# A change to a kernel

A Trainium2 kernel in raw Bass. Each change is traced through the code before it is run; then its result is given, and at the end why.

## The inputs

The reference program's inputs, by name, type and shape:

~~~text
L0_attn_hidden_states: float32 [2, 512, 256]
L0_attn_Wq: float32 [256, 2048]
L0_attn_Wk: float32 [256, 2048]
L0_attn_Wv: float32 [256, 2048]
L0_attn_Wo: float32 [2048, 256]
L0_attn_bo: float32 [256]
L0_ffn_router_w: float32 [256, 8]
L0_ffn_gate_w: float32 [8, 256, 256]
L0_ffn_up_w: float32 [8, 256, 256]
L0_ffn_down_w: float32 [8, 256, 256]
L0_ffn_shared_gate_w: float32 [256, 256]
L0_ffn_shared_up_w: float32 [256, 256]
L0_ffn_shared_down_w: float32 [256, 256]
L1_attn_Wqkv: float32 [256, 384]
L1_attn_bqkv: float32 [384]
L1_attn_Wo: float32 [256, 256]
L1_attn_bo: float32 [256]
L1_ffn_router_w: float32 [256, 8]
L1_ffn_gate_w: float32 [8, 256, 256]
L1_ffn_up_w: float32 [8, 256, 256]
L1_ffn_down_w: float32 [8, 256, 256]
L1_ffn_shared_gate_w: float32 [256, 256]
L1_ffn_shared_up_w: float32 [256, 256]
L1_ffn_shared_down_w: float32 [256, 256]
~~~

## The kernel

This version passes the check below. Parts that the changes do not touch are left out, as marked.

~~~python
from contextlib import ExitStack
import concourse.bass as bass
from concourse import mybir
F32 = mybir.dt.float32
F32R = mybir.dt.float32r
BF16 = mybir.dt.bfloat16
I32 = mybir.dt.int32
U32 = mybir.dt.uint32
ALU = mybir.AluOpType
ACT = mybir.ActivationFunctionType
AX = mybir.AxisListType
P = 128
B, S, D = 2, 512, 256
NT = B * S // P
TB = S // P
KC = D // P
EPS = 1e-5
BLOCKS = 4
INNER = 2048
SL = 512
NS = INNER // SL
CH = SL // P
HC = 64
NORMS = SL // HC
E, F = 8, 256
FC = F // P
NR = NT + E - 1
# ... lines 28 to 33 stand in the diff
    return u if u < NSF else u - NR
NQ, NKV, HD = 32, 8, 8
GH = NQ // NKV
QKV = HD * (NQ + 2 * NKV)
KEND = HD * (NQ + NKV)
HW = 32
NKT = B * NKV // GH
Q_AT, K_AT, LO_AT = (0, 1), (0, 2), (2, 1)
MAXAT, MAXN = 3 * HD, 3
VW = 32
NG = B * NKV
SCALE = float(1.0 / HD ** 0.5)
def build(nc, a, out):
    ctx = ExitStack()
    with ctx:
        def sem(name):
            return ctx.enter_context(nc.semaphore(name))
        def at(name, shape, dt, where):
            n = 1
            for d in shape[1:]:
                n *= d
            size = n * (2 if dt == BF16 else 4)
            t = nc.alloc_sbuf_tensor_at(name, shape, dt, offset=where[0])
            where[0] += (size + 31) // 32 * 32
            assert where[0] <= LIMIT, (name, where[0], LIMIT, here[0])
            return t
        base = nc.sbuf_base
        LIMIT = nc.sbuf_usable_end
        ctx.enter_context(nc.sbuf_tensor("arena", [P, (LIMIT - base - 256) // 4], F32))
        here = [(base + 31) // 32 * 32]
        x = at("x", [P, NT, D], F32, here)
        in_xn = [here[0]]
        xn_id = at("xn_id", [P, NT, D + 2], F32, here)
        xn = xn_id[:, :, 0:D]
        in_xT = [here[0]]
        xT = at("xT", [P, KC, B * S], F32, here)
        in_y, l1_in_y = [here[0]], [here[0]]
        y = at("y", [P, NT, D], F32, here)
        ident = at("ident", [P, P], F32, here)
        ones = at("ones", [P, P], F32, here)
        onesb = at("onesb", [P, P], BF16, here)
        below = at("below", [P, P], BF16, here)
        same_head = at("same_head", [P, P], F32, here)
        pick_r = at("pick_r", [P, CH, P], F32R, here)
        pick_q = at("pick_q", [P, NORMS, TB], F32, here)
        pick_row = at("pick_row", [P, NORMS], F32, here)
        lo_rows4 = at("lo_rows4", [P, TB], F32, here)
        lo_rows = at("lo_rows", [P, 1], F32, here)
        lo_sign = at("lo_sign", [P, 1], F32, here)
# ... lines 83 to 89 stand in the diff
        stat = at("stat", [P, NT, 6], F32, here)
        mv = at("mv", [P, NT, 2], F32, here)
        var = [at(f"var{i}", [P, NT], F32, here) for i in range(2)]
        nmean = [at(f"nmean{i}", [P, NT], F32, here) for i in range(2)]
        rstd = [at(f"rstd{i}", [P, NT], F32, here) for i in range(2)]
        shift = [at(f"shift{i}", [P, NT], F32, here) for i in range(2)]
        bo0 = at("bo0", [P, D], F32, here)
        bo1 = at("bo1", [P, D], F32, here)
        zeros = at("zeros", [P, D], F32, here)
        router = [at(f"router{l}", [P, KC, 32], F32, here) for l in range(2)]
        shared_gu = at("shared_gu", [P, KC, 2 * F], F32, here)
        shared_d = at("shared_d", [P, FC, D], F32, here)
        l0 = [here[0]]
        xT_hi = at("xT_hi", [P, KC, B * S], F32R, in_xT)
        xT_lo = at("xT_lo", [P, KC, B * S], F32R, in_y)
        xn_hi = at("xn_hi", [P, NT, D], F32R, l0)
        xn_lo = at("xn_lo", [P, NT, D], F32R, l0)
        wk_f, wq_f, wv_f = (at(n, [P, KC, SL], F32, l0) for n in ("wk_f", "wq_f", "wv_f"))
        wo_f = at("wo_f", [P, CH, D], F32, l0)
        wk_hi, wk_lo, wq_hi, wq_lo = (at(n, [P, KC, SL], F32R, l0) for n in ("wk_hi", "wk_lo", "wq_hi", "wq_lo"))
        k_hi = [at(f"k_hi{b}", [P, TB, SL], F32R, l0) for b in range(B)]
# ... lines 111 to 118 left out
        ksum = [at(f"ksum{b}", [P, SL], F32, w) for b, w in enumerate((in_xn, l0))]
        ksum_t = at("ksum_t", [P, 2, SL], F32, l0)
        nk = [at(f"nk{b}", [P, CH * 34], F32, in_xn) for b in range(B)]
        rec = at("rec", [P, P], F32, in_xn)
        rec_hi = at("rec_hi", [P, P], F32R, in_xn)
        rec_sgn = at("rec_sgn", [P, P], F32, in_xn)
        rec2 = [at(f"rec2_{b}", [P, SL], F32R, w) for b, w in enumerate((in_xn, l0))]
        me = [here[0]]
# ... lines 127 to 132 stand in the diff
        sg = [at(f"sg{i}", [P, F], F32, me) for i in range(2)]
# ... lines 134 to 141 stand in the diff
        hot = at("hot", [P, NT, E], BF16, me)
        last_max = at("last_max", [P, NT], F32, me)
        cnt = at("cnt", [P, E], F32, me)
# ... lines 145 to 158 stand in the diff
        kT = [at(f"kT{n}", [P, S], F32R, l1) for n in range(NKT)]
        l1[0] = max(l1[0], me[0])
        qs = [at(f"qs{b}", [P, TB, NQ, HW], F32, l1) for b in range(B)]
        ks = [at(f"ks{b}", [P, TB, NKV, HW], F32, l1) for b in range(B)]
        vals = at("vals", [P, NT, NKV, VW], F32, l1)
        bqkv, bqkv_in = (at(n, [P, QKV], F32, l1) for n in ("bqkv", "bqkv_in"))
        wqkv_in = at("wqkv_in", [P, KC, QKV], F32, l1)
        wqkv = at("wqkv", [P, KC, QKV], F32, l1)
        wo1 = at("wo1", [P, KC, D], F32, l1)
        mx = [at(f"mx{i}", [P, TB, GH], F32, l1) for i in range(2)]
        mr = [at(f"mr{i}", [P, TB, GH], F32, l1) for i in range(2)]
        mp = at("mp", [P, MAXN, TB * GH], BF16, l1)
        dn = at("dn", [P, TB, GH], F32, l1)
        qT1 = [at(f"qT1_{i}", [P, S], F32R, l1_in_y) for i in range(2)]
# ... lines 173 to 180 stand in the diff
        const_casts = sem("const_casts")
        zeroed = sem("zeroed")
        var_ready, rstd_ready = ([sem(f"{n}_{of}") for of in "xy"] for n in ("var_ready", "rstd_ready"))
# ... lines 184 to 186 left out
        numbered = sem("numbered")
# ... lines 188 to 191 left out
        w_hi_ready, w_lo_ready = ({n: sem(f"w_{p}_{n}") for n in "kq"} for p in ("hi", "lo"))
        split_hi, split_lo, xT_lo_ready = sem("split_hi"), sem("split_lo"), sem("xT_lo_ready")
        product = sem("product")
# ... lines 195 to 200 left out
        y_ready = sem("y_ready")
        pool_chain = sem("pool_chain")
        def per_layer(name):
            return [sem(f"{name}{l}") for l in range(2)]
# ... lines 205 to 211 stand in the diff
        xg_loaded = [[sem(f"xg_loaded{l}_{i}") for i in range(NXG)] for l in range(2)]
        xgT_made, xgT_ready = per_layer("xgT_made"), per_layer("xgT_ready")
        gu_made, silu_ready, h_ready = per_layer("gu_made"), per_layer("silu_ready"), per_layer("h_ready")
        hT_made, hT_ready = per_layer("hT_made"), per_layer("hT_ready")
        d_made, yr_ready = per_layer("d_made"), per_layer("yr_ready")
# ... lines 217 to 252 left out
        def made(s, n):
            return PRODUCTS.index((s, n)) + 1
# ... lines 255 to 261 left out
        def load(eng, dst, src, s):
            return eng.dma_start(dst, src).then_inc(s, 16)
        def sync_program(sp):
# ... lines 265 to 268 left out
            rows = a["L0_attn_Wo"].rearrange("(j p) n -> p j n", p=P)
            stage = {"k": wk_f, "q": wq_f, "v": wv_f, "o": wo_f}
            for s in range(NS):
                if s:
                    sp.wait_ge(w_hi_ready["k"], s)
                    sp.wait_ge(w_lo_ready["k"], s)
                load(sp, stage["k"][:], cols["k"][:, :, s * SL:(s + 1) * SL], w_loaded["k"])
                if s:
                    sp.wait_ge(w_hi_ready["q"], s)
                    sp.wait_ge(w_lo_ready["q"], s)
                load(sp, stage["q"][:], cols["q"][:, :, s * SL:(s + 1) * SL], w_loaded["q"])
                if s:
                    sp.wait_ge(product, made(s - 1, ("KV", 1, 0)))
                load(sp, stage["v"][:], cols["v"][:, :, s * SL:(s + 1) * SL], w_loaded["v"])
                if s:
# ... lines 284 to 289 stand in the diff
            for t in range(NT):
                sp.wait_ge(x_summed, (BLOCKS - 1) * NT + t + 1)
                sp.dma_start(out.rearrange("b (t p) d -> p (b t) d", p=P)[:, t, :], x[:, t, :]).then_inc(stored, 16)
            sp.wait_ge(stored, 16 * NT)
        def small_loads(sp):
            for dst, name in ((bo0, "L0_attn_bo"), (bo1, "L1_attn_bo")):
                load(sp, dst[:], a[name].partition_broadcast(P), small_loaded)
# ... lines 297 to 307 stand in the diff
            if l:
                sp.wait_ge(gu_made[0], NU)
                sp.wait_ge(d_made[0], NU)
            for i, n in enumerate(("gate", "up")):
                load(sp, shared_gu[:, :, i * F:(i + 1) * F], a[f"{pre}shared_{n}_w"].rearrange("(c p) f -> p c f", p=P),
# ... lines 313 to 331 stand in the diff
                load(sp, wqkv_in[:], a["L1_attn_Wqkv"].rearrange("(c p) n -> p c n", p=P), l1_loaded)
                load(sp, bqkv_in[:], a["L1_attn_bqkv"].partition_broadcast(P), l1_loaded)
# ... lines 334 to 343 stand in the diff
            def link(ins):
                count[0] += 1
                ins.then_inc(pool_chain, 1)
                pool.wait_ge(pool_chain, count[0])
            def weight_lo(n, s):
                full, hi, lo = {"k": (wk_f, wk_hi, wk_lo), "q": (wq_f, wq_hi, wq_lo)}[n]
                if s:
# ... lines 351 to 357 stand in the diff
            g.affine_select(out=ident[:], in_=ident[:], compare_op=ALU.not_equal, fill=1.0, base=0,
                            pattern=[[-1, P]], channel_multiplier=1).then_inc(consts, 1)
            tables(pool, link)
# ... lines 361 to 373 left out
        def tables(pool, link):
            g = nc.gpsimd
            link(g.memset(below[:], 1.0))
            g.affine_select(out=below[:], in_=below[:], compare_op=ALU.is_gt, fill=0.0, base=0,
                            pattern=[[1, P]], channel_multiplier=-1).then_inc(consts, 1)
            link(g.memset(up_to[:], 1.0))
            g.affine_select(out=up_to[:], in_=up_to[:], compare_op=ALU.is_ge, fill=0.0, base=0,
                            pattern=[[1, E], [-1, E]], channel_multiplier=0).then_inc(consts, 1)
            kw = dict(channel_multiplier=0, allow_small_or_imprecise_dtypes=True)
# ... lines 383 to 389 stand in the diff
                g.memset(router[l][:], 0.0).then_inc(consts, 1)
            for zero in (kv[0], kv[1], rec2[1]):
                g.memset(zero[:].bitcast(F32), 0.0).then_inc(rec_zeroed, 1)
        def pool_rstd(pool, of, p, half):
            sl = slice(half * TB, (half + 1) * TB)
            n = 2 * p + half
            pool.wait_ge(consts, 3)
            pool.wait_ge(var_ready[of], 2 * (n + 1))
            nc.gpsimd.tensor_tensor(rstd[of][:, sl], var[of][:, sl], mhalf[:, sl], ALU.pow).then_inc(rstd_ready[of], 1)
            pool.wait_ge(rstd_ready[of], 2 * n + 1)
            nc.gpsimd.tensor_tensor(shift[of][:, sl], nmean[of][:, sl], rstd[of][:, sl],
                                    ALU.mult).then_inc(rstd_ready[of], 1)
# ... lines 402 to 412 left out
        def order_heads(pool):
            g = nc.gpsimd
            pool.wait_ge(l1_loaded, 48)
            rows = [(wqkv[:, c], wqkv_in[:, c]) for c in range(KC)] + [(bqkv[:], bqkv_in[:])]
# ... lines 417 to 423 left out
        def pool_l0(pool, link, weight_lo):
            g = nc.gpsimd
            for half in range(2):
                sl = slice(half * TB, (half + 1) * TB)
                pool.wait_ge(split_hi, half + 1)
                g.tensor_tensor(xn_lo[:, sl], xn[:, sl], xn_hi[:, sl].bitcast(F32), ALU.subtract).then_inc(split_lo, 1)
# ... lines 430 to 435 left out
            for s in range(NS):
                for b in range(B):
                    pool.wait_ge(dve_done, dve_through(s, ("K", b, TB - 1)))
                    hi, lo = k_hi[b][:].bitcast(F32), k_lo[b][:].bitcast(F32)
                    if s:
                        pool.wait_ge(product, made(s - 1, ("S", b, 0)))
                    if s or b:
                        pool.wait_ge(ksum_ready, s * B + b)
# ... lines 444 to 448 left out
                    g.tensor_tensor(ksum[b][:], ksum_t[:, 0], ksum_t[:, 1], ALU.add).then_inc(ksum_ready, 1)
                if s + 1 < NS:
                    weight_lo("k", s + 1)
                    weight_lo("q", s + 1)
            for b in range(B):
                for j in range(CH):
                    pool.wait_ge(q_hi_ready, ((NS - 1) * B + b) * CH + j + 1)
                    g.tensor_tensor(q_lo[b][:, j], q[b][:, j], q_hi[b][:, j].bitcast(F32),
# ... lines 457 to 476 stand in the diff
                pool.wait_ge(yr_ready[l], NSF + r + 1)
                g.indirect_dma_start(routed_y[l][:, :], bass.IndirectOffsetOnAxis(
                    ap=xg[r % NXG][:, D:D + 1].bitcast(U32), axis=0), yr[r % 4][:], None).then_inc(yr_stored[l][r % 4], 16)
# ... lines 480 to 482 left out
        def vector_program(dve):
            v = nc.vector
            count = [0]
            def link(ins):
                count[0] += 1
                ins.then_inc(dve_chain, 1)
                dve.wait_ge(dve_chain, count[0])
# ... lines 490 to 494 left out
            dve.wait_ge(consts, 4)
            by_row = ident[:].rearrange("p (t q r) -> p r t q", t=TB, r=NORMS)
            v.tensor_reduce(pick_q[:], by_row[:, :, :, 0:2], AX.X, ALU.add).then_inc(const_casts, 1)
            v.tensor_reduce(lo_rows4[:], ident[:].rearrange("p (t r) -> p t r", t=TB)[:, :, NORMS:2 * NORMS], AX.X,
                            ALU.add).then_inc(const_casts, 1)
            dve.wait_ge(const_casts, 2)
            v.tensor_reduce(pick_row[:], pick_q[:], AX.X, ALU.add).then_inc(const_casts, 1)
            v.tensor_reduce(lo_rows[:], lo_rows4[:], AX.X, ALU.add).then_inc(const_casts, 1)
            dve.wait_ge(const_casts, 4)
            v.tensor_scalar(lo_sign[:], lo_rows[:], 2.0, -1.0, ALU.mult, ALU.add).then_inc(const_casts, 1)
            for i in range(2):
                for j in range(2):
                    v.memset(same_head[i * HC:(i + 1) * HC, j * HC:(j + 1) * HC], float(i == j)).then_inc(const_casts, 1)
            def tile_stats(src, t):
                mark(v.bn_stats(stat[:, t, :], src[:, t, :]))
            def close_stats(of, half):
                settle()
                sl = slice(half * TB, (half + 1) * TB)
# ... lines 513 to 515 left out
                v.tensor_scalar(var[of][:, sl], mv[:, sl, 1], EPS, None, ALU.add).then_inc(var_ready[of], 1)
                v.tensor_scalar(nmean[of][:, sl], mv[:, sl, 0], -1.0, None, ALU.mult).then_inc(var_ready[of], 1)
            def y_tiles(p, tiles, make_y):
                for t in tiles:
                    make_y(t)
                for t in tiles:
                    dve.wait_ge(y_ready, p * NT + t + 1)
# ... lines 523 to 544 left out
            def normalise_x(p, half):
                dve.wait_ge(rstd_ready[0], 2 * (2 * p + half) + 1)
                for t in range(half * TB, (half + 1) * TB):
                    v.tensor_scalar(xn[:, t, :], x[:, t, :], mv[:, t, 0:1], rstd[0][:, t:t + 1], ALU.subtract,
                                    ALU.mult).then_inc(xn_ready[half], 1)
# ... lines 550 to 610 left out
        def dve_l0(dve, link, mark, settle, first_batch):
# ... lines 612 to 615 left out
            for s, n in BY_DVE:
                kind, b, i = n
                pt = bank(s, n)
                if (s, kind, b) == (0, "S", 0):
                    v.tensor_copy(pick_r[:].rearrange("p j (h c) -> p (j h) c", c=HC),
                                  pick_row[:].unsqueeze(2).to_broadcast([P, NORMS, HC])).then_inc(const_casts, 1)
                if kind in ("K", "KVO"):
                    dve.wait_ge(act_done, act_through(s, n))
                else:
                    dve.wait_ge(product, made(s, n))
# ... lines 626 to 628 left out
                if kind == "K":
                    if s:
                        dve.wait_ge(ksum_ready, (s - 1) * B + b + 1)
# ... lines 632 to 647 left out
                elif kind == "N":
# ... lines 649 to 653 left out
                    for t in range(TB):
                        rows, cols = slice(t * 32, (t + 1) * 32), slice(t * P, (t + 1) * P)
                        v.scalar_tensor_tensor(rec2[b][rows, cols], rec[rows, :], lo_rows[rows, 0:1], rec_sgn[rows, :],
                                               ALU.mult, ALU.subtract).then_inc(rec_ready, 1)
# ... lines 658 to 671 left out
        def dve_moe(dve, link, l, normalise_x):
            v = nc.vector
            def gated(u):
                r = routed(u)
                dve.wait_ge(silu_ready[l], u + 1)
                if u >= 2:
                    dve.wait_ge(hT_made[l], u - 1)
                up = ps[2 + u % 2][:, F:2 * F]
                if r is None:
                    ins = v.tensor_tensor(h[u % 2][:], sg[u % 2][:], up, ALU.mult)
                else:
                    ins = v.scalar_tensor_tensor(h[u % 2][:], up, xg[r % NXG][:, D + 1:D + 2], sg[u % 2][:], ALU.mult, ALU.mult)
                ins.then_inc(h_ready[l], 1)
            def take_down(u):
                dve.wait_ge(d_made[l], u + 1)
                r = routed(u)
                if r is not None and r >= 4:
                    dve.wait_ge(yr_stored[l][r % 4], 16 * (r // 4))
                dst = y_shared[:, shared_tile(u), :] if r is None else yr[r % 4][:]
# ... lines 691 to 734 stand in the diff
            for i in range(3, NU + 2):
                if i < NU:
                    gated(i)
                take_down(i - 2)
# ... lines 739 to 741 left out
            def moe_y(t):
                if t % 2 == 0:
                    dve.wait_ge(gathered[l][t // 2], 16)
                v.tensor_tensor(y[:, t, :], y[:, t, :], y_shared[:, t, :], ALU.add).then_inc(y_ready, 1)
            return moe_y
        def scalar_program(act):
# ... lines 748 to 753 left out
            def weight_hi(n, s):
                full, hi = {"k": (wk_f, wk_hi), "q": (wq_f, wq_hi)}[n]
                if s:
                    act.wait_ge(product, made(s - 1, (n.upper(), 1, TB - 1)))
                    act.wait_ge(w_lo_ready[n], s)
                act.wait_ge(w_loaded[n], 16 * (s + 1))
                nc.scalar.activation(hi[:], full[:], ACT.Copy).then_inc(w_hi_ready[n], 1)
            def normalise(p, half):
                act.wait_ge(rstd_ready[0], 2 * (2 * p + half + 1))
                for t in range(half * TB, (half + 1) * TB):
                    nc.scalar.activation(xn[:, t, :], x[:, t, :], ACT.Identity, bias=shift[0][:, t:t + 1],
                                         scale=rstd[0][:, t:t + 1]).then_inc(xn_ready[half], 1)
# ... lines 766 to 780 left out
            for s, n in PRODUCTS:
                kind, b, i = n
                pt = bank(s, n)
                if (s, n) in BY_ACT:
                    act.wait_ge(product, made(s, n))
                    if kind == "K":
                        if s:
                            act.wait_ge(ksum_ready, (s - 1) * B + b + 1)
# ... lines 789 to 791 left out
                    elif kind == "Q":
                        if s:
                            act.wait_ge(q_lo_ready, ((s - 1) * B + b) * CH + i + 1)
# ... lines 795 to 818 left out
        def act_moe(act, l, turn):
            def silu(u):
# ... lines 821 to 825 left out
                nc.scalar.activation(sg[u % 2][:], ps[2 + u % 2][:, 0:F], ACT.Silu, **kw).then_inc(silu_ready[l], 1)
            def copy_h(u):
                act.wait_ge(hT_made[l], u + 1)
                if u >= 2:
                    act.wait_ge(d_made[l], u - 1)
                nc.scalar.activation(hT[u % 2][:], ps[4 + u % 2][:, 0:F].rearrange("p (c n) -> p c n", c=FC),
                                     ACT.Copy).then_inc(hT_ready[l], 1)
            def copy_rows(r):
                act.wait_ge(xgT_made[l], r + 1)
                if r >= 2:
# ... lines 836 to 849 stand in the diff
                    silu(i)
                copy_h(i - 1)
                for r in rows_at_unit(i):
                    copy_rows(r)
        def rows_at_unit(i):
            return [0, 1] if i == NSF - 1 else [i + 2 - NSF] if NSF <= i and i + 2 - NSF < NR else []
        def tensor_program(pe):
            mm = nc.tensor.matmul
            def turn_x(p, parts):
                if p == 0:
                    pe.wait_ge(consts, 4)
                for i in parts:
                    bank_no = TURN_X[p][i]
                    if bank_no in TURN_X[p][:i]:
                        pe.wait_ge(xT_ready, 4 * p + TURN_X[p].index(bank_no) + 1)
                    for t in (2 * i, 2 * i + 1):
                        pe.wait_ge(xn_ready[t // TB], TB * p + t % TB + 1)
                        for c in range(KC):
                            last = nc.tensor.transpose(ps[bank_no][:, c * 256 + t % 2 * P:c * 256 + (t % 2 + 1) * P],
                                                       xn[:, t, c * P:(c + 1) * P], ident[:])
                    last.then_inc(xT_made, 1)
# ... lines 871 to 874 left out
        def pe_l0(pe, turn_x):
            mm = nc.tensor.matmul
            turn_x(0, range(2))
            def out_mm(s, b, t, j):
                o = acc[b][t // 2][:, t % 2 * D:(t % 2 + 1) * D]
                tok = slice(t * P, (t + 1) * P)
                return split_mm(o, (q_hi[b][:, j, tok], q_lo[b][:, j, tok]), (kvo_hi[b][:, j], kvo_lo[b][:, j]),
                                start=(s == 0 and j == 0 and t % 2 == 0), stop=(s == NS - 1 and j == CH - 1),
                                skip_group_check=True)
            for s, n in STREAM:
                kind, b, i = n
                if kind == "OUT":
                    if i % 2 == 0:
                        pe.wait_ge(dve_done, dve_through(s, ("KVO", b, i // 2)))
                    pe.wait_ge(q_lo_ready, (s * B + b) * CH + i + 1)
                    for t in range(TB):
                        last = out_mm(s, b, t, i)
                        if s == NS - 1 and i == CH - 1 and t % 2:
                            last.then_inc(out_done, 1)
# ... lines 894 to 902 left out
                if kind == "K":
                    if (s, b, i) == (0, 0, 1):
                        turn_x(0, range(2, 4))
                    if (b, i) == (0, 0):
                        pe.wait_ge(w_lo_ready["k"], s + 1)
# ... lines 908 to 913 left out
                elif kind == "Q":
                    if (b, i) == (0, 0):
                        pe.wait_ge(w_lo_ready["q"], s + 1)
# ... lines 917 to 920 left out
                elif kind == "G":
# ... lines 922 to 924 left out
                    for t in range(TB):
                        pe.wait_ge(dve_done, dve_through(s, ("K", b, t)))
                        last = split_mm(pt[:], (xn_hi[:, b * TB + t, ch], xn_lo[:, b * TB + t, ch]),
                                        (k_hi[b][:, t], k_lo[b][:, t]), t == 0, t == TB - 1)
                elif kind == "S":
                    pe.wait_ge(ksum_ready, s * B + b + 1)
                    for j in range(CH):
                        last = mm(pt[:, j * P:(j + 1) * P], ksum[b][:, j * P:(j + 1) * P], ones[:], start=True, stop=True)
                elif kind == "KV":
                    pe.wait_ge(w_loaded["v"], 16 * (s + 1))
                    pe.wait_ge(act_done, act_through(s, ("G", b, KC - 1)))
                    for j in range(CH):
                        for c in range(KC):
                            for h in range(2):
                                ch = slice(j * P + h * HC, j * P + (h + 1) * HC)
                                last = mm(pt[h * HC:(h + 1) * HC, j * HC:(j + 1) * HC], wv_f[:, c, ch], kx[:, c, ch],
                                          start=(c == 0), stop=(c == KC - 1), skip_group_check=True)
                elif kind == "N":
                    pe.wait_ge(dve_done, dve_through(s, ("S", b, 0)))
                    pe.wait_ge(act_done, act_through(s, ("Q", b, CH - 1)))
                    for j in range(CH):
                        for t in range(TB):
                            last = mm(pt[t * 32:(t + 1) * 32, 0:P], nk[b][:, j * 32:(j + 1) * 32],
                                      q[b][:, j, t * P:(t + 1) * P], start=(j == 0), stop=(j == CH - 1),
                                      skip_group_check=True)
                elif kind == "KVO":
                    pe.wait_ge(w_loaded["o"], 16 * (s + 1))
                    pe.wait_ge(dve_done, dve_through(s, ("KV", b, 0)))
                    for j in (2 * i, 2 * i + 1):
                        last = mm(pt[:, j % 2 * D:(j % 2 + 1) * D], kv[b][:, j], wo_f[:, j], start=True, stop=True)
                else:
                    pe.wait_ge(rec_ready, (s * B + b + 1) * TB)
                    if (s, b, i) == (0, 0, 0):
                        pe.wait_ge(const_casts, CASTS)
                    last = mm(pt[:], pick_r[:, i], rec2[b][:], start=True, stop=True)
                last.then_inc(product, 1)
        def pe_moe(pe, l, turn_x):
            mm = nc.tensor.matmul
            p = 2 * l + 1
            if l == 0:
                pe.wait_ge(small_loaded, SMALL)
            def logits(half):
# ... lines 967 to 990 stand in the diff
                if u >= 2:
                    pe.wait_ge(h_ready[l], u - 1)
                if r is None:
# ... lines 994 to 997 left out
                    for c in range(KC):
                        last = mm(ps[2 + u % 2][:], xT[:, c, t * P:(t + 1) * P], shared_gu[:, c],
                                  start=(c == 0), stop=(c == KC - 1))
                else:
                    if r == 0:
                        pe.wait_ge(moe_w[l], 16 * 3 * E)
                    pe.wait_ge(xgT_ready[l], r + 1)
                    for c in range(KC):
                        last = mm(ps[2 + u % 2][:], xgT[r % 2][:, c], w_gu[:, bass.ds(experts[r], 1), c, :],
                                  start=(c == 0), stop=(c == KC - 1))
                last.then_inc(gu_made[l], 1)
            def turn_h(u):
# ... lines 1010 to 1012 left out
                for c in range(FC):
                    last = nc.tensor.transpose(ps[4 + u % 2][:, c * P:(c + 1) * P], h[u % 2][:, c * P:(c + 1) * P], ident[:])
                last.then_inc(hT_made[l], 1)
            def turn_rows(r):
                pe.wait_ge(xg_loaded[l][r % NXG], 16 * (r // NXG + 1))
                if r >= 2:
                    pe.wait_ge(xgT_ready[l], r - 1)
                for c in range(KC):
                    last = nc.tensor.transpose(ps[r % 2][:, c * P:(c + 1) * P], xg[r % NXG][:, c * P:(c + 1) * P], ident[:])
                last.then_inc(xgT_made[l], 1)
# ... lines 1023 to 1031 stand in the diff
                    last = mm(ps[6 + u % 2][:, 0:D], hT[u % 2][:, c], w, start=(c == 0), stop=(c == FC - 1))
                last.then_inc(d_made[l], 1)
            experts = {}
            turn_x(p, range(2))
            pe.wait_ge(y_ready, p * NT)
# ... lines 1037 to 1050 stand in the diff
                if i <= NU:
# ... lines 1052 to 1058 stand in the diff
        STEPS = NG * TB
        LAG = 6
        PROJ_AT = STEPS
        PROJ_BANK = [ps[2]] * TB + ps[TB:NT]
        QKV_BANK = (4, 5, 6, 7, 3, 4, 6, 6)
# ... lines 1064 to 1066 left out
        AV_BANK, TURN_BANK = 6, 7
# ... lines 1068 to 1413 left out
~~~

## The check

Each version is built for the chip and then run in the instruction-level simulator with its race detector on. The run must end, and the outputs must be finite and agree with the reference within bounds. A version can fail by a data race, a semaphore race, a deadlock, NaN or inf, wrong values, a read of memory that it has not written, or a refusal by the build. The simulator fills memory that was never written with NaN and refuses most reads of bytes that still belong to an earlier tile.

## Change 1, to the kernel above

~~~diff
--- before.py
+++ after.py
@@ -28,6 +28,8 @@
 NSF = 6
 NXG = 8
 NU = NT + NR
+REGION = B * S
+SORTED = E * REGION + (NR - NT) * P
 def routed(u):
     return u - NSF if NSF <= u < NSF + NR else None
 def shared_tile(u):
@@ -83,7 +85,8 @@
         up_to = at("up_to", [P, E, E], F32, here)
         rows_at = at("rows_at", [P, NT], F32, here)
         tile_no = at("tile_no", [P, 16], F32, here)
-        pad_no = at("pad_no", [P, NR, 2], U32, here)
+        pad_no = at("pad_no", [P, SORTED // P, 2], U32, here)
+        row_base = at("row_base", [P, E], F32, here)
         rank_key = at("rank_key", [P, E], F32, here)
         mhalf = at("mhalf", [P, NT], F32, here)
         warm = at("warm", [P, 1], F32, here)
@@ -127,6 +130,7 @@
         w_gu = at("w_gu", [P, E, KC, 2 * F], F32, me)
         in_wd = me[0]
         w_d = at("w_d", [P, E, FC, D], F32, me)
+        l1 = [me[0]]
         y_shared = at("y_shared", [P, NT, D], F32, me)
         xg = [at(f"xg{i}", [P, D + 2], F32, me) for i in range(NXG)]
         xgT = [at(f"xgT{i}", [P, KC, P], F32, me) for i in range(2)]
@@ -134,8 +138,7 @@
         h = [at(f"h{i}", [P, F], F32, me) for i in range(2)]
         hT = [at(f"hT{i}", [P, FC, P], F32, me) for i in range(2)]
         yr = [at(f"yr{i}", [P, D], F32, me) for i in range(4)]
-        lgT = at("lgT", [P, 2 * P], F32, me)
-        lg = at("lg", [P, NT, E], F32, me)
+        lgT = [at(f"lgT{i}", [P, 2 * P], F32, me) for i in range(2)]
         best = at("best", [P, NT], F32, me)
         half_score = at("half_score", [P, NT], F32, me)
         hot_f = at("hot_f", [P, NT, E], F32, me)
@@ -145,14 +148,15 @@
         cmp = at("cmp", [P, E, E], F32, me)
         tiles_of = at("tiles_of", [P, E], F32, me)
         tiles_end = at("tiles_end", [P, E], F32, me)
-        row0 = at("row0", [P, E], F32, me)
         place = at("place", [P, NT, E], F32, me)
         slot_f = at("slot_f", [P, NT], F32, me)
+        first_tile = at("first_tile", [P, 16], F32, me)
+        row_f = at("row_f", [P, 16], F32, me)
+        row = at("row", [P, 16], I32, me)
         slot = at("slot", [P, NT], U32, me)
         past = at("past", [P, 16, E], F32, me)
         expert_f = at("expert_f", [P, 16], F32, me)
         expert = at("expert", [P, 16], I32, me)
-        l1 = [here[0]]
         pr = [at(f"pr{i}", [P, GH, S], F32, l1) for i in range(3)]
         qkv = at("qkv", [P, NT, QKV], F32, l1)
         oT = at("oT", [P, S], F32, l1)
@@ -173,8 +177,8 @@
         qT2 = [at(f"qT2_{i}", [P, S], F32R, l1_in_y) for i in range(2)]
         psum = ctx.enter_context(nc.psum_tensor("psum", [P, 8 * 512], F32))
         ps = [psum[:, i * 512:(i + 1) * 512] for i in range(8)]
-        sorted_x = [nc.dram_tensor(f"sorted_x{l}", [NR * P, D + 2], F32).ap() for l in range(2)]
-        routed_y = [nc.dram_tensor(f"routed_y{l}", [NR + B * S, D], F32).ap() for l in range(2)]
+        sorted_x = [nc.dram_tensor(f"sorted_x{l}", [SORTED, D + 2], F32).ap() for l in range(2)]
+        routed_y = [nc.dram_tensor(f"routed_y{l}", [SORTED + B * S, D], F32).ap() for l in range(2)]
         x_loaded = [sem(f"x_loaded{i}") for i in range(NT // 2)]
         small_loaded = sem("small_loaded")
         consts = sem("consts")
@@ -205,7 +209,7 @@
         moe_w, shared_w = per_layer("moe_w"), per_layer("shared_w")
         lgT_ready, logits_made = per_layer("lgT_ready"), per_layer("logits_made")
         hot_ready, rank_made = per_layer("hot_ready"), per_layer("rank_made")
-        rank_read, logits_read = per_layer("rank_read"), per_layer("logits_read")
+        rank_read = per_layer("rank_read")
         slot_ready, expert_ready = per_layer("slot_ready"), per_layer("expert_ready")
         best_ready, score_ready, score_put = per_layer("best_ready"), per_layer("score_ready"), per_layer("score_put")
         scattered = per_layer("scattered")
@@ -284,6 +288,22 @@
                     sp.wait_ge(product, made(s - 1, ("KVO", 1, 1)))
                 load(sp, stage["o"][:], rows[:, s * CH:(s + 1) * CH, :], w_loaded["o"])
             small_loads(sp)
+            shared_loads(sp, 0)
+            pad_rows(sp, 0)
+            sp.wait_ge(w_hi_ready["q"], NS)
+            sp.wait_ge(w_lo_ready["q"], NS)
+            for e in (4, 5):
+                expert_gate_up(sp, 0, e)
+            sp.wait_ge(product, made(NS - 1, ("Q", 1, CH - 1)))
+            for e in range(E):
+                expert_down(sp, 0, e)
+            sp.wait_ge(product, made(NS - 1, ("G", 1, KC - 1)))
+            for e in range(4):
+                expert_gate_up(sp, 0, e)
+            sp.wait_ge(product, made(NS - 1, ("KV", 1, 0)))
+            expert_gate_up(sp, 0, 6)
+            sp.wait_ge(product, made(NS - 1, ("KVO", 1, 1)))
+            expert_gate_up(sp, 0, 7)
             for p in range(1, BLOCKS):
                 if p != 2:
                     sp_moe(sp, p // 2)
@@ -297,11 +317,17 @@
             sp.wait_ge(consts, N_CONSTS)
             for l in range(2):
                 load(sp, router[l][:, :, 0:E], a[f"L{l}_ffn_router_w"].rearrange("(c p) n -> p c n", p=P), small_loaded)
-            for l in range(2):
-                for i in range(NR):
-                    load(sp, sorted_x[l][i * P:(i + 1) * P, 0:D], zeros[:], zeroed)
-                sp.dma_start(sorted_x[l].rearrange("(r p) d -> p r d", p=P)[:, :, D:D + 2],
-                             pad_no[:].bitcast(F32), allow_slow_non_contiguous=True).then_inc(zeroed, 16)
+        def pad_rows(sp, l):
+            n = SORTED // P
+            rows = sorted_x[l].rearrange("(r p) d -> p r d", p=P)
+            load(sp, rows[:, :, 0:D], zeros[:].unsqueeze(1).to_broadcast([P, n, D]), zeroed)
+            sp.dma_start(rows[:, :, D:D + 2], pad_no[:].bitcast(F32), allow_slow_non_contiguous=True).then_inc(zeroed, 16)
+        def expert_gate_up(sp, l, e):
+            for i, n in enumerate(("gate", "up")):
+                load(sp, w_gu[:, e, :, i * F:(i + 1) * F],
+                     a[f"L{l}_ffn_{n}_w"][e].rearrange("(c p) f -> p c f", p=P), moe_w[l])
+        def expert_down(sp, l, e):
+            load(sp, w_d[:, e], a[f"L{l}_ffn_down_w"][e].rearrange("(c p) f -> p c f", p=P), moe_w[l])
         SMALL = 16 * 4
         def shared_loads(sp, l):
             pre = f"L{l}_ffn_"
@@ -313,19 +339,13 @@
                      shared_w[l])
             load(sp, shared_d[:], a[f"{pre}shared_down_w"].rearrange("(c p) f -> p c f", p=P), shared_w[l])
         def sp_moe(sp, l):
-            pre = f"L{l}_ffn_"
-            shared_loads(sp, l)
-            sp.wait_ge(y_ready, (2 * l + 1) * NT)
-            for e in range(E):
-                for i, n in enumerate(("gate", "up")):
-                    load(sp, w_gu[:, e, :, i * F:(i + 1) * F], a[f"{pre}{n}_w"][e].rearrange("(c p) f -> p c f", p=P),
-                         moe_w[l])
-                load(sp, w_d[:, e], a[f"{pre}down_w"][e].rearrange("(c p) f -> p c f", p=P), moe_w[l])
+            sp.wait_ge(expert_ready[l], 2)
             sp.wait_ge(scattered[l], 16 * NT)
             def fetch(r):
                 if r >= NXG:
                     sp.wait_ge(yr_stored[l][(r - NXG) % 4], 16 * ((r - NXG) // 4 + 1))
-                load(sp, xg[r % NXG][:], sorted_x[l][r * P:(r + 1) * P, :], xg_loaded[l][r % NXG])
+                at_row = sp.value_load(row[0:1, r:r + 1], min_val=0, max_val=SORTED - P)
+                load(sp, xg[r % NXG][:], sorted_x[l][bass.ds(at_row, P), :], xg_loaded[l][r % NXG])
             for r in range(NR):
                 fetch(r)
             if l == 0:
@@ -334,10 +354,16 @@
                 load(sp, wo1[:], a["L1_attn_Wo"].rearrange("(c p) n -> p c n", p=P), l1_loaded)
             for i in range(4):
                 sp.wait_ge(yr_stored[l][i], 16 * len([r for r in range(NR) if r % 4 == i]))
-            rows = routed_y[l][NR:, :].rearrange("(t p) d -> p t d", p=P)
+            rows = routed_y[l][SORTED:, :].rearrange("(t p) d -> p t d", p=P)
             for t in range(0, NT, 2):
                 load(sp, y[:, t:t + 2, :], rows[:, t:t + 2, :], gathered[l][t // 2])
-        N_CONSTS = 13
+            if l == 0:
+                shared_loads(sp, 1)
+                for e in range(E):
+                    expert_gate_up(sp, 1, e)
+                    expert_down(sp, 1, e)
+                pad_rows(sp, 1)
+        N_CONSTS = 14
         def gpsimd_program(pool):
             g = nc.gpsimd
             count = [0]
@@ -351,7 +377,8 @@
                     pool.wait_ge(product, made(s - 1, (n.upper(), 1, TB - 1)))
                 pool.wait_ge(w_hi_ready[n], s + 1)
                 g.tensor_tensor(lo[:], full[:], hi[:].bitcast(F32), ALU.subtract).then_inc(w_lo_ready[n], 1)
-            g.memset(zeros[:], 0.0).then_inc(consts, 1)
+            g.iota(row_base[:], pattern=[[REGION, E]], base=0, channel_multiplier=0,
+                   allow_small_or_imprecise_dtypes=True).then_inc(consts, 1)
             g.memset(ones[:], 1.0).then_inc(consts, 1)
             g.memset(mhalf[:], -0.5).then_inc(consts, 1)
             link(g.memset(ident[:], 0.0))
@@ -383,7 +410,8 @@
             g.iota(rows_at[:], pattern=[[P, NT]], base=0, **kw).then_inc(consts, 1)
             g.iota(tile_no[:], pattern=[[1, 16]], base=0, **kw).then_inc(consts, 1)
             link(g.memset(pad_no[:].bitcast(F32), 0.0))
-            g.iota(pad_no[:, :, 0:1], pattern=[[1, NR], [0, 1]], base=0, channel_multiplier=0).then_inc(consts, 1)
+            g.iota(pad_no[:, :, 0:1], pattern=[[P, SORTED // P], [0, 1]], base=0, channel_multiplier=1).then_inc(consts, 1)
+            g.memset(zeros[:], 0.0).then_inc(consts, 1)
             g.iota(rank_key[:], pattern=[[-1, E]], base=E, **kw).then_inc(consts, 1)
             g.memset(onesb[:], 1.0).then_inc(consts, 1)
             for l in range(2):
@@ -457,20 +485,21 @@
                                     ALU.subtract).then_inc(q_lo_ready, 1)
         def pool_moe(pool, l):
             g = nc.gpsimd
-            g.iota(xn_id[:, :, D:D + 1].bitcast(U32), pattern=[[P, NT], [0, 1]], base=NR,
+            g.iota(xn_id[:, :, D:D + 1].bitcast(U32), pattern=[[P, NT], [0, 1]], base=SORTED,
                    channel_multiplier=1).then_inc(numbered, 1)
             pool.wait_ge(numbered, l + 1)
-            pool.wait_ge(zeroed, 16 * 2 * (NR + 1))
+            pool.wait_ge(zeroed, 32 * (l + 1))
             for half in range(2):
+                sl = slice(half * TB, (half + 1) * TB)
                 pool.wait_ge(xn_ready[half], (2 * l + 2) * TB)
-            pool.wait_ge(score_ready[l], 1)
-            g.tensor_scalar(xn_id[:, :, D + 1:D + 2], half_score[:].unsqueeze(2), 0.5, 0.5, ALU.mult,
-                            ALU.add).then_inc(score_put[l], 1)
-            pool.wait_ge(score_put[l], 1)
-            pool.wait_ge(slot_ready[l], 1)
-            for t in range(NT):
-                g.indirect_dma_start(sorted_x[l][:, :], bass.IndirectOffsetOnAxis(ap=slot[:, t:t + 1], axis=0),
-                                     xn_id[:, t, :], None).then_inc(scattered[l], 16)
+                pool.wait_ge(score_ready[l], half + 1)
+                g.tensor_scalar(xn_id[:, sl, D + 1:D + 2], half_score[:, sl].unsqueeze(2), 0.5, 0.5, ALU.mult,
+                                ALU.add).then_inc(score_put[l], 1)
+                pool.wait_ge(score_put[l], half + 1)
+                pool.wait_ge(slot_ready[l], half + 1)
+                for t in range(half * TB, (half + 1) * TB):
+                    g.indirect_dma_start(sorted_x[l][:, :], bass.IndirectOffsetOnAxis(ap=slot[:, t:t + 1], axis=0),
+                                         xn_id[:, t, :], None).then_inc(scattered[l], 16)
             if l == 0:
                 pool_l1(pool)
             for r in range(NR):
@@ -691,44 +720,57 @@
                 v.tensor_copy(dst, ps[6 + u % 2][:, 0:D]).then_inc(yr_ready[l], 1)
             def complete(t):
                 v.tensor_scalar(x[:, t, :], x[:, t, :], shift[1][:, t:t + 1], None, ALU.add).then_inc(x_summed, 1)
+            def copy_logits(half):
+                dve.wait_ge(logits_made[l], 2 * half + 1)
+                v.tensor_copy(lgT[half][0:2 * 32, :], ps[6 + half][0:2 * 32, 0:2 * P]).then_inc(lgT_ready[l], 1)
+            def choose(half):
+                sl = slice(half * TB, (half + 1) * TB)
+                lg = ps[6 + half][:, 2 * P:3 * P].rearrange("p (i j m) -> p j i m", i=2, j=2)[:, :, :, 0:E]
+                four = hot_f[:, sl].rearrange("p (j i) e -> p j i e", i=2)
+                top = best[:, sl].rearrange("p (j i) -> p j i", i=2)
+                dve.wait_ge(logits_made[l], 2 * half + 2)
+                v.tensor_reduce(top, lg, AX.X, ALU.max).then_inc(best_ready[l], 1)
+                dve.wait_ge(best_ready[l], half + 1)
+                link(v.tensor_tensor(four, lg, top.unsqueeze(3).to_broadcast([P, 2, 2, E]), ALU.is_ge))
+                link(v.tensor_tensor(hot_f[:, sl], hot_f[:, sl], rank_key[:].unsqueeze(1).to_broadcast([P, TB, E]), ALU.mult))
+                link(v.tensor_reduce(last_max[:, sl], hot_f[:, sl], AX.X, ALU.max))
+                v.tensor_tensor(hot[:, sl], hot_f[:, sl], last_max[:, sl].unsqueeze(2).to_broadcast([P, TB, E]),
+                                ALU.is_equal).then_inc(hot_ready[l], 1)
+            def slots(half):
+                sl = slice(half * TB, (half + 1) * TB)
+                dve.wait_ge(rank_made[l], half + 1)
+                link(v.tensor_tensor(place[:, sl], ps[half][:, 0:TB * E].rearrange("p (t e) -> p t e", e=E),
+                                     row_base[:].unsqueeze(1).to_broadcast([P, TB, E]), ALU.add))
+                link(v.tensor_tensor(place[:, sl], place[:, sl], hot[:, sl], ALU.mult))
+                link(v.tensor_reduce(slot_f[:, sl], place[:, sl], AX.X, ALU.add))
+                v.tensor_copy(slot[:, sl], slot_f[:, sl]).then_inc(slot_ready[l], 1)
+            copy_logits(0)
+            normalise_x(2 * l + 1, 1)
             gated(0)
-            normalise_x(2 * l + 1, 1)
+            choose(0)
             gated(1)
-            dve.wait_ge(logits_made[l], 1)
-            v.tensor_copy(lgT[:], ps[7][:, 0:2 * P]).then_inc(lgT_ready[l], 1)
-            dve.wait_ge(logits_made[l], 2)
-            v.tensor_copy(lg[:].rearrange("p (j i) e -> p i j e", i=2),
-                          ps[7][:, 2 * P:4 * P].rearrange("p (i j m) -> p i j m", i=2, j=4)[:, :, :, 0:E]
-                          ).then_inc(logits_read[l], 1)
-            dve.wait_ge(logits_read[l], 1)
-            v.tensor_reduce(best[:], lg[:], AX.X, ALU.max).then_inc(best_ready[l], 1)
-            dve.wait_ge(best_ready[l], 1)
-            link(v.tensor_tensor(hot_f[:], lg[:], best[:].unsqueeze(2).to_broadcast([P, NT, E]), ALU.is_ge))
-            link(v.tensor_tensor(hot_f[:], hot_f[:], rank_key[:].unsqueeze(1).to_broadcast([P, NT, E]), ALU.mult))
-            link(v.tensor_reduce(last_max[:], hot_f[:], AX.X, ALU.max))
-            link(v.tensor_tensor(hot_f[:], hot_f[:], last_max[:].unsqueeze(2).to_broadcast([P, NT, E]), ALU.is_equal))
-            v.tensor_copy(hot[:], hot_f[:]).then_inc(hot_ready[l], 1)
-            dve.wait_ge(rank_made[l], 1)
-            counts = ps[7][:, NT * E:(NT + 1) * E]
-            link(v.tensor_copy(place[:], ps[7][:, 0:NT * E].rearrange("p (t e) -> p t e", e=E)))
-            v.tensor_copy(cnt[:], counts).then_inc(rank_read[l], 1)
+            copy_logits(1)
+            slots(0)
+            choose(1)
+            slots(1)
+            v.tensor_copy(cnt[:], ps[1][:, TB * E:(TB + 1) * E]).then_inc(rank_read[l], 1)
+            take_down(0)
+            gated(2)
             dve.wait_ge(rank_read[l], 1)
             link(v.tensor_tensor(cmp[:], cnt[:].unsqueeze(2).to_broadcast([P, E, NT]),
                                  rows_at[:].unsqueeze(1).to_broadcast([P, E, NT]), ALU.is_gt))
             link(v.tensor_reduce(tiles_of[:], cmp[:], AX.X, ALU.add))
             link(v.tensor_tensor(cmp[:], up_to[:], tiles_of[:].unsqueeze(1).to_broadcast([P, E, E]), ALU.mult))
             link(v.tensor_reduce(tiles_end[:], cmp[:], AX.X, ALU.add))
-            link(v.tensor_tensor(row0[:], tiles_end[:], tiles_of[:], ALU.subtract))
-            link(v.tensor_scalar(row0[:], row0[:], float(P), None, ALU.mult))
-            link(v.tensor_tensor(place[:], place[:], row0[:].unsqueeze(1).to_broadcast([P, NT, E]), ALU.add))
-            link(v.tensor_tensor(place[:], place[:], hot_f[:], ALU.mult))
-            link(v.tensor_reduce(slot_f[:], place[:], AX.X, ALU.add))
-            v.tensor_copy(slot[:], slot_f[:]).then_inc(slot_ready[l], 1)
-            take_down(0)
-            gated(2)
             link(v.tensor_tensor(past[:], tile_no[:].unsqueeze(2).to_broadcast([P, 16, E]),
                                  tiles_end[:].unsqueeze(1).to_broadcast([P, 16, E]), ALU.is_ge))
             link(v.tensor_reduce(expert_f[:], past[:], AX.X, ALU.add))
+            link(v.tensor_tensor(past[:], past[:], tiles_end[:].unsqueeze(1).to_broadcast([P, 16, E]), ALU.mult))
+            link(v.tensor_reduce(first_tile[:], past[:], AX.X, ALU.max))
+            link(v.tensor_tensor(row_f[:], tile_no[:], first_tile[:], ALU.subtract))
+            link(v.scalar_tensor_tensor(row_f[:], expert_f[:], float(REGION // P), row_f[:], ALU.mult, ALU.add))
+            link(v.tensor_scalar(row_f[:], row_f[:], float(P), None, ALU.mult))
+            v.tensor_copy(row[:], row_f[:]).then_inc(expert_ready[l], 1)
             link(v.tensor_scalar(expert_f[:], expert_f[:], float(E - 1), None, ALU.min))
             v.tensor_copy(expert[:], expert_f[:]).then_inc(expert_ready[l], 1)
             dve.wait_ge(rstd_ready[1], 8 * l + 4)
@@ -836,14 +878,18 @@
                     act.wait_ge(gu_made[l], NSF + r - 1)
                 nc.scalar.activation(xgT[r % 2][:], ps[r % 2][:, 0:D].rearrange("p (c n) -> p c n", c=KC),
                                      ACT.Copy).then_inc(xgT_ready[l], 1)
+            def score(half):
+                sl = slice(half * TB, (half + 1) * TB)
+                act.wait_ge(best_ready[l], half + 1)
+                nc.scalar.activation(half_score[:, sl], best[:, sl], ACT.Tanh, scale=0.5).then_inc(score_ready[l], 1)
             silu(0)
             silu(1)
-            copy_h(0)
             turn(2 * l + 1, 2)
             turn(2 * l + 1, 3)
+            copy_h(0)
+            score(0)
             copy_h(1)
-            act.wait_ge(best_ready[l], 1)
-            nc.scalar.activation(half_score[:], best[:], ACT.Tanh, scale=0.5).then_inc(score_ready[l], 1)
+            score(1)
             silu(2)
             for i in range(3, NU + 1):
                 if i < NU:
@@ -967,24 +1013,34 @@
                 for j in (2 * half, 2 * half + 1):
                     pe.wait_ge(xT_ready, 4 * p + j + 1)
                     for c in range(KC):
-                        last = mm(ps[7][j * 32:(j + 1) * 32, 0:2 * P], router[l][:, c], xT[:, c, j * 2 * P:(j + 1) * 2 * P],
-                                  start=(c == 0), stop=(c == KC - 1), skip_group_check=True)
+                        last = mm(ps[6 + half][j % 2 * 32:(j % 2 + 1) * 32, 0:2 * P], router[l][:, c],
+                                  xT[:, c, j * 2 * P:(j + 1) * 2 * P], start=(c == 0), stop=(c == KC - 1),
+                                  skip_group_check=True)
+                last.then_inc(logits_made[l], 1)
+            def turn_logits(half):
+                pe.wait_ge(lgT_ready[l], half + 1)
+                for i in range(2):
+                    last = nc.tensor.transpose(ps[6 + half][:, 2 * P + i * HC:2 * P + (i + 1) * HC],
+                                               lgT[half][0:HC, i * P:(i + 1) * P], ident[0:HC, 0:HC])
+                last.then_inc(logits_made[l], 1)
+            def rank_cols(t):
+                half = min(t, NT - 1) // TB
+                return ps[half][:, (t - half * TB) * E:(t - half * TB + 1) * E]
+            def earlier_ranks():
+                for t in range(TB, NT + 1):
+                    for j in range(TB):
+                        mm(rank_cols(t), onesb[:], hot[:, j], start=(t == TB and j == 0), stop=False,
+                           skip_group_check=True)
+            def ranks(half):
+                pe.wait_ge(hot_ready[l], half + 1)
+                for t in range(half * TB, (half + 1) * TB):
+                    for j in range(half * TB, t):
+                        mm(rank_cols(t), onesb[:], hot[:, j], start=(j == 0 and not half), stop=False, skip_group_check=True)
+                    last = mm(rank_cols(t), below[:], hot[:, t], start=(t == 0), stop=True, skip_group_check=True)
                 if half:
-                    last.then_inc(logits_made[l], 1)
-            def turn_logits():
-                pe.wait_ge(lgT_ready[l], 1)
-                for i in range(2):
-                    last = nc.tensor.transpose(ps[7][:, (2 + i) * P:(3 + i) * P], lgT[:, i * P:(i + 1) * P], ident[:])
-                last.then_inc(logits_made[l], 1)
-            def ranks():
-                pe.wait_ge(hot_ready[l], 1)
-                for t in range(NT):
-                    o = ps[7][:, t * E:(t + 1) * E]
-                    for j in range(t):
-                        mm(o, onesb[:], hot[:, j], start=(j == 0), stop=False)
-                    mm(o, below[:], hot[:, t], start=(t == 0), stop=True)
-                for j in range(NT):
-                    last = mm(ps[7][:, NT * E:(NT + 1) * E], onesb[:], hot[:, j], start=(j == 0), stop=(j == NT - 1))
+                    for j in range(TB, NT):
+                        last = mm(rank_cols(NT), onesb[:], hot[:, j], start=False, stop=(j == NT - 1),
+                                  skip_group_check=True)
                 last.then_inc(rank_made[l], 1)
             def gate_up(u):
                 r = routed(u)
@@ -1023,9 +1079,7 @@
             def down(u):
                 r = routed(u)
                 pe.wait_ge(hT_ready[l], u + 1)
-                if u == 1:
-                    pe.wait_ge(rank_read[l], 1)
-                elif u:
+                if u >= 2:
                     pe.wait_ge(yr_ready[l], u - 1)
                 for c in range(FC):
                     w = shared_d[:, c] if r is None else w_d[:, bass.ds(experts[r], 1), c, :]
@@ -1037,14 +1091,17 @@
             logits(0)
             gate_up(0)
             gate_up(1)
+            turn_logits(0)
+            turn_x(p, range(2, 4))
             turn_h(0)
-            turn_x(p, range(2, 4))
+            logits(1)
             turn_h(1)
+            ranks(0)
+            turn_logits(1)
             down(0)
-            logits(1)
-            turn_logits()
+            earlier_ranks()
             gate_up(2)
-            ranks()
+            ranks(1)
             for i in range(3, NU + 2):
                 if i < NU:
                     gate_up(i)
@@ -1052,7 +1109,7 @@
                     turn_h(i - 1)
                 for r in rows_at_unit(i):
                     if r == 0:
-                        pe.wait_ge(expert_ready[l], 1)
+                        pe.wait_ge(expert_ready[l], 2)
                     experts[r] = pe.value_load(expert[0:1, r:r + 1], min_val=0, max_val=E - 1)
                     turn_rows(r)
                 down(i - 2)
~~~

### Trace

1. The diff, in order.
- SORTED = 8*1024 + 7*128 = 9088 rows (71 tiles). `pad_no` grows to 71 tiles; `row_base` is new.
- `l1` starts after `w_d`. `lgT` becomes two tiles; `lg` and `row0` go; `first_tile`, `row_f`, `row` are new.
- DRAM tensors grow. `logits_read` goes.
- sync: layer 0 weights are loaded into dying attention buffers, pads come by broadcast, `fetch` uses a loaded row, and layer 1 weights follow the layer 0 gather.
- gpsimd: `N_CONSTS` is 14, pad ids change, scatter runs in halves.
- vector: `copy_logits`, `choose`, `slots`, then the row table. scalar: `score(half)`.
- tensor: logits in banks 6 and 7, ranks in banks 0 and 1, new order, and `rank_read` leaves `down`.

2. Space. Up to `zeros` the fixed part is 32832 (x, xn_id, xT, y) + 4096 (ident to pick_r) + 256 (pick_q to lo_sign) + 1056 (up_to to warm, with pad_no at 576) + 512 (statistics) + 3072 = 41824. Routers 512 and shared weights 6144 give 48480. `w_gu` + `w_d` = 32768 + 16384 = 49152. After them `me` takes 28928 through `yr`, 2048 for `lgT`, 1984 for small tiles: 32960. `l1` takes pr 24576 + qkv 12288 + oT 2048 + kT 8192 = 47104, which wins the max. The rest of `l1` is 60832. The end is 48480 + 49152 + 47104 + 60832 = 205568, against 208 KiB = 212992 before the base: 7424 spare. The base is not printed; the arena held a similar small reserve already. The `l0` total is not printed; it moves by only 480 bytes.

3. Constants: row_base 1, ones 2, mhalf 3, ident 4, below 5, up_to 6, rows_at 7, tile_no 8, pad_no 9, zeros 10, rank_key 11, onesb 12, routers 13 and 14. This equals `N_CONSTS`. `pool.wait_ge(consts, 3)` still covers `mhalf`, and 4 still covers `ident`. Does DVE read `row_base` unordered? sync waits for 14, loads the routers, PE waits for `SMALL`, and DVE waits for `logits_made`; ordered.

4. Early weights. Offsets from `here[0]`: experts 0-1 lie on xn_hi, 2-3 on xn_lo, 4 on wk_f, 5 on wq_f, 6 on wv_f, 7 on wo_f; w_d (32768-49152) on wk_hi, wk_lo, wq_hi, wq_lo. Is wk_f free when only the "q" semaphores are waited on? Pool issues `weight_lo("k", s + 1)` before "q", and k's own wait is `w_hi_ready["k"]` >= s+1, so q's fourth lo implies both k readers finished; a Q7 core takes instructions in order, so all cores finishing q have finished k. w_d waits for the last Q product. K products must be earlier: the Q operands come in the same in-order stream, whose list is not printed. xn_hi and xn_lo are read by G, waited on at ("G", 1, KC-1). wv_f waits for KV of batch 1, wo_f for ("KVO", 1, 1). PE completes matmuls in order, so these counts cover earlier ones.

5. `moe_w`: 8 experts times 3 loads times 16 = 384 = `16 * 3 * E` in each layer. Layer 1 loads follow `shared_loads(sp, 1)`, which waits for `gu_made[0]` and `d_made[0]` at NU. Do they hit attention 1 tiles? Those in `l1` now start after w_d, and `qT1` and `qT2` lie on `y`, so none are hit.

6. The moved `l1`. pr lies over y_shared, xg, xgT, sg, h; qkv over hT's tail, yr, lgT and the small tiles. Layer 0 readers of these end before attention 1 computes: sync waits for every `yr_stored` before the gather, and `moe_y` waits for `gathered` before y_ready. Layer 1 xg loads wait for `expert_ready[1]` 2 and all scatters, behind y_ready 24 on PE. silu and gated wait for PE products after `pe.wait_ge(y_ready, p * NT)`. Early pool_l1 work targets tiles past offset 38912 at least, beyond me's 32960 (its omitted lines could not have used pr or qkv while they lay on live w_gu).

7. Pads. `zeroed` rises by 32 per layer; pool waits for 32, then 64. Layer 1 pads are issued after sync saw `scattered[0]`, so the first wait cannot be met by them. Ids are 128*r + p, each row its own number; tokens start at 9088; routed_y has 10112 rows. Descriptors: 9088 data rows over 16 engines is 568 each, far under 65,535.

8. Logits. Half 0: pairs j=0,1 go to bank 6 partitions 0-31 and 32-63; half 1 likewise in bank 7. Transpose i takes lgT[0:64] to columns 256+64i. Element (i, j, m) is at 64i+32j+m, which is the `"p (i j m)"` view; hot_f tile is 2j+i. Each operand has three free dims and only one is in PSUM. `logits_made` goes 1 logits(0), 2 turn(0), 3 logits(1), 4 turn(1); DVE waits 1, 2, 3, 4 in that order.

9. Ranks. Half 0, bank 0: each t>0 clears bits at j=0, but earlier groups are finished and data stays. Bank 1: the only start is t=4, j=0; t=5..8 find clear bits and overwrite, then add. ranks(1) never starts, so t=7 sums tiles 0-3, 4-6 and below. t=8 is columns 32-40, which `cnt` reads after rank_made 2. Right sums.

10. Does bank 0 or 1 still hold transposed x? logits(1) waits for `xT_ready` 4p+4 before ranks(0), so all evacuations are done. Is bank 6 free for down(0)? ranks(0) waited for hot_ready 1, after DVE's reads of bank 6. Bank 7 for down(1)? ranks(1) waited for hot_ready 2. The removed `rank_read` wait is thereby replaced. turn_rows(0) and (1) wait for `expert_ready` 2, after slots and cnt.

11. Could the new orders cycle? PE turn_logits(0) needs copy_logits(0), DVE's first item. turn_x(2,3) needs normalise_x, second. turn_h(0) needs gated(0) and silu(0). logits(1) needs ACT turns 2 and 3, placed before copy_h(0). score(0) needs choose(0), fed by turn_logits(0). turn_h(1) needs gated(1), ranks(0) needs hot 1, turn_logits(1) needs copy_logits(1), which needs only logits(1). down(0) needs copy_h(0). slots(0) needs ranks(0); choose(1) follows; ranks(1) then slots(1); silu(2) comes after score(1), which needs choose(1). take_down(0) and gated(2) follow. No cycle.

12. Row table. `past * tiles_end` with max gives the expert's first tile. With 8 full tiles of one expert, r=3 gives expert*8+3. For a tail with total 8, r=14 gives 64+6=70, times 128 = 8960 = SORTED-P, the bound. `cmp` takes cnt broadcast to NT=8=E. Every dependent DVE step is linked; `row` then `expert` raise expert_ready to 1 and 2, and both sync and PE wait for 2.

13. Scatter halves: pool writes scores only for tiles of `sl`, waits for score_put half+1 and slot_ready half+1. Slots are region base plus rank, unique, exact in fp32. `slots` reads hot after rank_made, which follows hot_ready through PE. xn tiles of the two halves are disjoint.

14. Weighing. No fault was met. The riskiest access is down(1) into bank 7 without the old wait, closed by `pe.wait_ge(hot_ready[l], half + 1)` in ranks(1). Remaining doubt lies in the unprinted product order, TURN_X and the `l1` overlays. The forecast is that it should pass.

Verdict before the run: it passes the check (chance of passing: 82 in 100).

### Result

The version passed the check. It also gave the right result on a Trainium2 chip.

## Why change 1 passed

A near version failed with a data race:

~~~text
RaceCondition: Single-core race (core 0)
WRITE(routed_y0) without proper synchronization with prior op WRITE(routed_y0) that updates yr_stored0_0 to 16, but this WRITE only waited on yr_stored0_0 >= 0. Both are SDMA packets (numbered per (queue, engine) ring, over the whole run, in the order their producers registered them): prior is packet #8 on SWDGE queue 0 (qPoolDynamic) engine 8; current is packet #10 on SWDGE queue 0 (qPoolDynamic) engine 8: same ring (engine 8), but no packet from #8 up to (not including) #10 carries DMB or WB, and a bit on the later packet itself orders nothing before it. Remedy: DMB or WB on the earlier pack [cut]
[cut]
~~~

From that version to this one (the hunks that bear on the fault; 3 others are left out):

~~~diff
--- before.py
+++ after.py
@@ -30,5 +30,5 @@
 NU = NT + NR
 REGION = B * S
-UNUSED = E * REGION
+SORTED = E * REGION + (NR - NT) * P
 def routed(u):
     return u - NSF if NSF <= u < NSF + NR else None
@@ -86,4 +86,5 @@
         rows_at = at("rows_at", [P, NT], F32, here)
         tile_no = at("tile_no", [P, 16], F32, here)
+        pad_no = at("pad_no", [P, SORTED // P, 2], U32, here)
         row_base = at("row_base", [P, E], F32, here)
         rank_key = at("rank_key", [P, E], F32, here)
@@ -177,6 +178,6 @@
         psum = ctx.enter_context(nc.psum_tensor("psum", [P, 8 * 512], F32))
         ps = [psum[:, i * 512:(i + 1) * 512] for i in range(8)]
-        sorted_x = [nc.dram_tensor(f"sorted_x{l}", [UNUSED + P, D + 2], F32).ap() for l in range(2)]
-        routed_y = [nc.dram_tensor(f"routed_y{l}", [P + B * S, D], F32).ap() for l in range(2)]
+        sorted_x = [nc.dram_tensor(f"sorted_x{l}", [SORTED, D + 2], F32).ap() for l in range(2)]
+        routed_y = [nc.dram_tensor(f"routed_y{l}", [SORTED + B * S, D], F32).ap() for l in range(2)]
         x_loaded = [sem(f"x_loaded{i}") for i in range(NT // 2)]
         small_loaded = sem("small_loaded")
@@ -318,7 +319,8 @@
                 load(sp, router[l][:, :, 0:E], a[f"L{l}_ffn_router_w"].rearrange("(c p) n -> p c n", p=P), small_loaded)
         def pad_rows(sp, l):
-            n = UNUSED // P + 1
-            load(sp, sorted_x[l].rearrange("(r p) d -> p r d", p=P), pad_row[:].unsqueeze(1).to_broadcast([P, n, D + 2]),
-                 zeroed)
+            n = SORTED // P
+            rows = sorted_x[l].rearrange("(r p) d -> p r d", p=P)
+            load(sp, rows[:, :, 0:D], zeros[:].unsqueeze(1).to_broadcast([P, n, D]), zeroed)
+            sp.dma_start(rows[:, :, D:D + 2], pad_no[:].bitcast(F32), allow_slow_non_contiguous=True).then_inc(zeroed, 16)
         def expert_gate_up(sp, l, e):
             for i, n in enumerate(("gate", "up")):
@@ -343,5 +345,5 @@
                 if r >= NXG:
                     sp.wait_ge(yr_stored[l][(r - NXG) % 4], 16 * ((r - NXG) // 4 + 1))
-                at_row = sp.value_load(row[0:1, r:r + 1], min_val=0, max_val=UNUSED)
+                at_row = sp.value_load(row[0:1, r:r + 1], min_val=0, max_val=SORTED - P)
                 load(sp, xg[r % NXG][:], sorted_x[l][bass.ds(at_row, P), :], xg_loaded[l][r % NXG])
             for r in range(NR):
@@ -408,6 +410,7 @@
             g.iota(rows_at[:], pattern=[[P, NT]], base=0, **kw).then_inc(consts, 1)
             g.iota(tile_no[:], pattern=[[1, 16]], base=0, **kw).then_inc(consts, 1)
-            link(g.memset(pad_row[:], 0.0))
-            g.iota(pad_row[:, D:D + 1].bitcast(U32), pattern=[[0, 1]], base=0, channel_multiplier=1).then_inc(consts, 1)
+            link(g.memset(pad_no[:].bitcast(F32), 0.0))
+            g.iota(pad_no[:, :, 0:1], pattern=[[P, SORTED // P], [0, 1]], base=0, channel_multiplier=1).then_inc(consts, 1)
+            g.memset(zeros[:], 0.0).then_inc(consts, 1)
             g.iota(rank_key[:], pattern=[[-1, E]], base=E, **kw).then_inc(consts, 1)
             g.memset(onesb[:], 1.0).then_inc(consts, 1)
@@ -483,8 +486,8 @@
         def pool_moe(pool, l):
             g = nc.gpsimd
-            g.iota(xn_id[:, :, D:D + 1].bitcast(U32), pattern=[[P, NT], [0, 1]], base=P,
+            g.iota(xn_id[:, :, D:D + 1].bitcast(U32), pattern=[[P, NT], [0, 1]], base=SORTED,
                    channel_multiplier=1).then_inc(numbered, 1)
             pool.wait_ge(numbered, l + 1)
-            pool.wait_ge(zeroed, 16 * (l + 1))
+            pool.wait_ge(zeroed, 32 * (l + 1))
             for half in range(2):
                 sl = slice(half * TB, (half + 1) * TB)
@@ -767,5 +770,5 @@
             link(v.tensor_tensor(row_f[:], tile_no[:], first_tile[:], ALU.subtract))
             link(v.scalar_tensor_tensor(row_f[:], expert_f[:], float(REGION // P), row_f[:], ALU.mult, ALU.add))
-            link(v.tensor_scalar(row_f[:], row_f[:], float(P), float(UNUSED), ALU.mult, ALU.min))
+            link(v.tensor_scalar(row_f[:], row_f[:], float(P), None, ALU.mult))
             v.tensor_copy(row[:], row_f[:]).then_inc(expert_ready[l], 1)
             link(v.tensor_scalar(expert_f[:], expert_f[:], float(E - 1), None, ALU.min))
~~~

The easiest place to break is the pad rows that pass through the unserialised `g.indirect_dma_start(routed_y[l][:, :], ...)` stores. Each store takes its destination rows from column D of `xg`, and the printed wait, `yr_ready`, says nothing about the previous store.

The near version filled every 128-row block of `sorted_x` with `pad_row`, whose ids are the partition number, 0 to 127. Partly filled tiles of different experts then aimed pad rows at the same rows of `routed_y0`. Its clamp to `UNUSED` also sent surplus tiles to one block. The message reports this: two writes of `routed_y0`, the later having waited only for `yr_stored0_0 >= 0`. The prior write is r = 0; the later is not named, likely r = 2.

Here `pattern=[[P, SORTED // P], [0, 1]]` with `channel_multiplier=1` gives pad row 128r + p its own number, 0 to 9087, and tokens start at 9088. Without the clamp, the 15 fetched blocks are distinct, the last possible starting at 8960. So no two stores name one row.

The rule comes from the message. The Trainium skill's DMA page agrees: two DMAs through one engine are unordered without a completion wait. The kernel before the change used the tile number as id, also distinct between tiles.

The trace in hindsight. The forecast was right. Step 7 ("each row its own number") with step 12 (block 70, row 8960) holds the deciding facts. Neither step says that overlapping ids would make two unordered stores race, and step 14 names bank 7 as the riskiest access instead. Its closing of that bank is sound.

Recounted: 205568 bytes at the end of `l1`, 14 constants, `moe_w` 384, 10112 rows in `routed_y`, 568 descriptors per engine for the zero rows.

Step 4 rested on the unprinted product order, step 6 on left-out `pool_l1` lines, and step 10 on an unseen `TURN_X`. The simulator pass settles these for the checker. The chip run shows a right result for that run.

To carry over. When a change alters filler row ids, or which block a surplus tile fetches, check that no two indirect stores without a completion wait between them name the same destination row, even a row nobody reads.
